# A change to a kernel

A Trainium2 kernel in raw Bass for eight cores. Each change is traced through the code before it is run; then its result is given, and at the end why.

## The inputs

From the reference program:

~~~python
kernel_name = 'mk_seq_postln_d1_jaxref_1024_ce3937'
def setup_inputs(seed: int = 0):
    np.random.seed(seed)
    _w = jnp.asarray
    def _L0_attn_setup():
        import jax, jax.numpy as jnp
        import numpy as np
        HEADS = 16
        NUM_CHUNKS = 8
        key = jax.random.key(seed)
        ks = jax.random.split(key, 6)
        B, T, C = (4, 4096, 1024)
        s = 1.0 / np.sqrt(C)
        x = jax.random.normal(ks[0], (B, T, C), jnp.float32)
        Wqkv = jax.random.normal(ks[1], (3 * C, C), jnp.float32) * s
        Wout = jax.random.normal(ks[2], (C, C), jnp.float32) * s
        bout = jnp.zeros((C,), jnp.float32)
        Wl1 = jax.random.normal(ks[3], (64, 1), jnp.float32)
        bl1 = jnp.zeros((64,), jnp.float32)
        Wl2 = jax.random.normal(ks[4], (HEADS, 64), jnp.float32) * 0.125
        bl2 = jnp.zeros((HEADS,), jnp.float32)
        return dict(x=x, Wqkv=Wqkv, Wout=Wout, bout=bout, Wl1=Wl1, bl1=bl1, Wl2=Wl2, bl2=bl2)
    _L0_attn_in = _L0_attn_setup()
    def _L0_ffn_setup():
        import jax, jax.numpy as jnp
        import numpy as np
        E = 8
        key = jax.random.key(seed)
        k0, k1, k2, k3 = jax.random.split(key, 4)
        B, S, H, F = (4, 4096, 1024, 4096)
        x = jax.random.normal(k0, (B, S, H), jnp.float32)
        Wr = jax.random.normal(k1, (E, H), jnp.float32) * 0.02
        W1 = jax.random.normal(k2, (E, H, F), jnp.float32) * 0.02
        b1 = jnp.zeros((E, F), jnp.float32)
        W2 = jax.random.normal(k3, (E, F, H), jnp.float32) * 0.02
        b2 = jnp.zeros((E, H), jnp.float32)
        return {'x': x, 'Wr': Wr, 'W1': W1, 'b1': b1, 'W2': W2, 'b2': b2}
    _L0_ffn_in = _L0_ffn_setup()
    _d = {
        "L0_attn_x": _L0_attn_in["x"],
        "L0_attn_Wqkv": _L0_attn_in["Wqkv"],
        "L0_attn_Wout": _L0_attn_in["Wout"],
        "L0_attn_bout": _L0_attn_in["bout"],
        "L0_attn_Wl1": _L0_attn_in["Wl1"],
        "L0_attn_bl1": _L0_attn_in["bl1"],
        "L0_attn_Wl2": _L0_attn_in["Wl2"],
        "L0_attn_bl2": _L0_attn_in["bl2"],
        "L0_ffn_Wr": _L0_ffn_in["Wr"],
        "L0_ffn_W1": _L0_ffn_in["W1"],
        "L0_ffn_b1": _L0_ffn_in["b1"],
        "L0_ffn_W2": _L0_ffn_in["W2"],
        "L0_ffn_b2": _L0_ffn_in["b2"],
    }
    _x0 = _d["L0_attn_x"]
    _d["L0_attn_x"] = jax.random.normal(jax.random.fold_in(jax.random.key(seed), 1), (8, 2048, 1024), dtype=_x0.dtype)
    del _x0
    return _d
~~~

## The kernel

This version passes the check below. Parts that the changes do not touch are left out, as marked.

~~~python
import numpy as np
import ml_dtypes
import concourse.bass as bass
import concourse.mybir as mybir
from concourse.bass_utils import run_bass_kernel_spmd
F32 = mybir.dt.float32
BF16 = mybir.dt.bfloat16
I32 = mybir.dt.int32
AF = mybir.ActivationFunctionType
ALU = mybir.AluOpType
AX = mybir.AxisListType
T = 2048
C = 1024
H = 16
FF = 4096
NE = 8
EPS = 1e-5
MAGIC = 0x5F1FFFF9
K1 = 0.703952253
K2 = 2.38924456
NP = 32
NU = 64
NT = 16
HS = 70
SEM_NAMES = (
    "cst", "lc", "c_id", "bout_in", "b2_in", "pos", "iota", "logpos", "h1", "small",
    "lam_mm", "lam", "lamb_mm", "lamb",
    "tr_mm", "tr_out", "b6_mm", "b6_out", "b7_mm", "b7_out", "sc_mm", "av_mm", "av_out",
    "mx", "ex", "rc", "psc", "xb", "bn", "mv", "lnv", "rs", "nw", "nrm", "nrmb",
    "h_mm", "gelu", "y_mm", "z2", "rt_mm", "rt_sb", "rtt_mm", "rsm", "rex", "p7", "nmr",
    "x1id", "xb2", "bn2", "mv2", "lnv2", "rs2", "nrm2",
) + tuple(f"wq{j}" for j in range(8)) + tuple(f"wk{j}" for j in range(8)) \
  + tuple(f"wv{n}" for n in range(4)) + tuple(f"wo{n}" for n in range(4)) \
  + tuple(f"xt{b}{n}" for b in range(2) for n in range(4)) \
  + tuple(f"lam_st{i}" for i in range(4)) + tuple(f"lam_in{i}" for i in range(4)) \
  + tuple(f"xr_in{i}" for i in range(6)) + tuple(f"z_st{i}" for i in range(6)) \
  + tuple(f"w1img{i}" for i in range(4)) + tuple(f"w2img{i}" for i in range(8)) \
  + tuple(f"w1_in{i}" for i in range(4)) + tuple(f"w2_in{i}" for i in range(8)) \
  + tuple(f"x1_in{i}" for i in range(2)) + tuple(f"out{i}" for i in range(4))
WO_HS = [23 + 2 * w for w in range(16)] + [57, 59, 61, 63, 64, 65, 66, 67]
WO_BY_HS = {i: w for w, i in enumerate(WO_HS)}
# ... lines 42 to 45 left out
SLOT = [(t + 2) % 6 for t in range(NT)]
TURN = [SLOT[:t].count(SLOT[t]) for t in range(NT)]
def x_chunk_at(i):
    s, r = divmod(i - 2, 16)
    return (s + 1, r // 2) if 1 <= s <= 2 and r in (0, 2, 4, 6) else None
TR_USERS = []
B6_USERS = []
B7_USERS = []
for i in range(HS):
    g, odd = divmod(i, 2)
    if i >= 6:
        TR_USERS.append(("t", i - 6))
    if not odd:
        if g < NP:
            B6_USERS.append(("q", g))
            B7_USERS.append(("k", g))
    else:
        if g == 0:
            B6_USERS.append(("v", 0))
        if g + 1 < NP:
            B6_USERS.append(("v", g + 1))
    if i in WO_BY_HS:
        B7_USERS.append(("wo", WO_BY_HS[i]))
    if i in X1_BY_HS:
        TR_USERS.append(("x1", X1_BY_HS[i]))
B7_USERS += [("wo", w) for w in range(24, 32)]
TR_USERS += [("x1", t) for t in range(11, 16)]
TR_AT = {b: n + 1 for n, b in enumerate(TR_USERS)}
B6_AT = {b: n + 1 for n, b in enumerate(B6_USERS)}
B7_AT = {b: n + 1 for n, b in enumerate(B7_USERS)}
def build_nc():
    nc = bass.Bass("TRN2", target_bir_lowering=False, dynamic_dma_scratch_size=16384)
    x_d = nc.dram_tensor("x", [T, C], F32, kind="ExternalInput")
    xt_d = nc.dram_tensor("xt", [4, 128, 4096], F32, kind="ExternalInput")
    wqk_d = nc.dram_tensor("wqk", [16, 128, 1024], F32, kind="ExternalInput")
    wv_d = nc.dram_tensor("wv", [4, 128, 2048], F32, kind="ExternalInput")
    wo_d = nc.dram_tensor("wo", [4, 128, 2048], F32, kind="ExternalInput")
    bout_d = nc.dram_tensor("bout", [C], F32, kind="ExternalInput")
    cst_d = nc.dram_tensor("cst", [128, 160], F32, kind="ExternalInput")
    lc_d = nc.dram_tensor("lc", [128, 344], F32, kind="ExternalInput")
    w1_d = nc.dram_tensor("w1", [C, FF], F32, kind="ExternalInput")
    w2_d = nc.dram_tensor("w2", [FF, C], F32, kind="ExternalInput")
    b2_d = nc.dram_tensor("b2", [C], F32, kind="ExternalInput")
    out_d = nc.dram_tensor("out", [T, C], F32, kind="ExternalOutput")
    w1img_d = nc.dram_tensor("w1img", [128, 32768], BF16, kind="Internal")
    w2img_d = nc.dram_tensor("w2img", [128, 32768], BF16, kind="Internal")
    lam_d = nc.dram_tensor("lamd", [H, T], F32, kind="Internal")
    z1_d = nc.dram_tensor("z1d", [T, C], F32, kind="Internal")
    ident_bf_d = nc.inline_tensor(np.eye(128, dtype=ml_dtypes.bfloat16), name="cidbf")
    A = nc.alloc_sbuf_tensor
    at = nc.alloc_sbuf_tensor_at
    identbf = A("identbf", [128, 128], BF16)
    cst = A("cst_sb", [128, 160], F32)
    wrT = A("wrT", [128, 64], BF16)
    mv = A("mv", [128, 32], F32)
    rstd = A("rstd", [128, 16], F32)
# ... lines 102 to 120 left out
    a_x1T = nc.lookup_mloc(x1T).addr
# ... lines 122 to 124 left out
    a_w2 = nc.lookup_mloc(w2sb).addr
    w1r = at("w1r", [128, 24576], BF16, offset=a_wq)
    xT = at("xT", [128, 8192], BF16, offset=a_h)
    qT = at("qT", [128, 2048], BF16, offset=a_h + 16384)
    kT = at("kT", [128, 2048], BF16, offset=a_h + 20480)
    vtok = at("vtok", [128, 4096], BF16, offset=a_h + 24576)
    pex = at("pex", [128, 4096], BF16, offset=a_w2)
    pts = at("pts", [128, 2048], BF16, offset=a_w2 + 8192)
    lams = at("lams", [128, 2048], F32, offset=a_w2 + 12288)
    x1bf = at("x1bf", [128, 2048], BF16, offset=a_w2 + 28672)
    woT = at("woT", [128, 8192], BF16, offset=a_w2 + 32768)
    aoT = at("aoT", [128, 8192], BF16, offset=a_w2 + 49152)
    xring = at("xring", [128, 4096], F32, offset=a_w1f)
    h1 = at("h1", [64, 2048], F32, offset=a_x1T)
    lamrow = at("lamrow", [16, 2048], F32, offset=a_x1T + 8192)
    iota = at("iota_sb", [64, 512], F32, offset=a_x1T + 16384)
    lc = at("lc_sb", [128, 344], F32, offset=a_x1T + 18432)
    wl1col, bl1col, bl2col, bl2rep = lc[0:64, 272:273], lc[0:64, 273:274], lc[0:16, 274:275], lc[:, 275:277]
    identf = cst[:, 32:160]
    sc_ps = nc.alloc_psum_tensor("sc_ps", [128, 2048], F32)
    tr_ps = nc.alloc_psum_tensor("tr_ps", [128, 1024], BF16)
    av_ps = nc.alloc_psum_tensor("av_ps", [128, 512], F32)
    b6_ps = nc.alloc_psum_tensor("b6_ps", [128, 512], F32)
    b7_ps = nc.alloc_psum_tensor("b7_ps", [128, 512], F32)
    y_ps = (tr_ps[:, :].bitcast(F32), av_ps[:, :], b6_ps[:, :], b7_ps[:, :])
    sem = {s: nc.alloc_semaphore(name=s) for s in SEM_NAMES}
    def ap(t, row, np_, p0, c0, *dims):
        return bass.AP(t, p0 * row + c0, [[row, np_], *[list(d) for d in dims]])
    def xa(t, jh=None):
        buf, o = (xring, SLOT[t] * 1024) if SLOT[t] < 4 else (xres, (SLOT[t] - 4) * 1024)
        if jh is None:
            return buf[:, o:o + 1024]
        return buf[:, o + jh * 512:o + jh * 512 + 512]
    def xf(t, jh=None):
        o = (t % 2) * 1024
        if jh is None:
            return xres[:, o:o + 1024]
        return xres[:, o + jh * 512:o + jh * 512 + 512]
    def rows(d, t):
        return bass.AP(d, t * 128 * 1024, [[1024, 128], [1, 1024]])
    def w1_at(f, cc):
        fb, f8 = divmod(f, 8)
        if fb == 3:
            return w1f[:, cc * 1024 + f8 * 128:cc * 1024 + f8 * 128 + 128]
        o = fb * 8192 + cc * 1024 + f8 * 128
        return w1r[:, o:o + 128]
    W2_PLACE = (0, 1, 2, 4, 5, 6, 7, 3)
    def w2_at(f, jh):
        o = W2_PLACE[f // 4] * 4096 + (f % 4) * 1024 + jh * 512
        return w2sb[:, o:o + 512]
    def sync_program(e):
        e.dma_start(cst[:, :], cst_d.ap()).then_inc(sem["cst"], 16)
        e.dma_start(identbf[:, :], ident_bf_d.ap()).then_inc(sem["c_id"], 16)
        for s in range(4):
            e.wait_ge(sem["lam"], s + 1)
            e.dma_start(bass.AP(lam_d, s * 512, [[T, 16], [1, 512]]),
                        ap(lamrow, 2048, 16, 0, s * 512, (1, 512))).then_inc(sem[f"lam_st{s}"], 16)
            if s == 0:
                e.wait_ge(sem["lam_st0"], 16)
                lam_load(e, 2)
                lam_load(e, 3)
        e.dma_start(bbc[:, :], bass.AP(bout_d, 0, [[0, 128], [1, 1024]])).then_inc(sem["bout_in"], 16)
        for s in range(1, 4):
            e.wait_ge(sem[f"lam_st{s}"], 16)
        for step in range(36):
            if step + 4 < NP:
                e.wait_ge(sem["b7_out"], B7_AT[("k", step)])
                lam_load(e, step + 4)
            if 5 <= step < 11:
                xa_load(e, step - 5)
            if step in Z1_STEP:
                z1_store(e, Z1_STEP[step])
            if step - 3 in Z1_STEP and Z1_STEP[step - 3] + 6 < NT:
                xa_load(e, Z1_STEP[step - 3] + 6)
            if step == 31:
                e.wait_ge(sem["b6_mm"], B6_AT[("v", 31)])
                e.wait_ge(sem["b7_mm"], B7_AT[("k", 31)])
                for fb in range(3):
                    e.wait_ge(sem[f"w1img{fb}"], 128)
                    e.dma_start(w1r[:, fb * 8192:fb * 8192 + 8192],
                                bass.AP(w1img_d, fb * 8192, [[32768, 128], [1, 8192]])).then_inc(sem[f"w1_in{fb}"], 16)
        for t in range(11, 14):
            z1_store(e, t)
# ... lines 208 to 210 left out
        e.wait_ge(sem["w1img3"], 128)
        e.dma_start(w1f[:, :], bass.AP(w1img_d, 3 * 8192, [[32768, 128], [1, 8192]])).then_inc(sem["w1_in3"], 16)
        z1_store(e, 14)
        e.wait_ge(sem["b7_mm"], B7_AT[("wo", 31)])
        for n in range(3, 7):
            w2_load(e, n)
        z1_store(e, 15)
        e.wait_ge(sem["xb"], 16)
        e.dma_start(bbc[:, :], bass.AP(b2_d, 0, [[0, 128], [1, 1024]])).then_inc(sem["b2_in"], 16)
        e.wait_ge(sem["tr_mm"], TR_AT[("x1", 15)])
        w2_load(e, 7)
# ... lines 222 to 231 left out
                e.wait_ge(sem[f"out{2 * (t % 2)}"], 16 * (t // 2 + 1))
                e.wait_ge(sem[f"out{2 * (t % 2) + 1}"], 16 * (t // 2 + 1))
                e.dma_start(xf(t), rows(z1_d, t + 2)).then_inc(sem[f"x1_in{t % 2}"], 16)
        for n in range(4):
            e.wait_ge(sem[f"out{n}"], 128)
        e.nop()
    def lam_load(e, g):
        s, p = divmod(g, 8)
        for hh in range(2):
            e.dma_start(ap(lams, 2048, 64, 64 * hh, (g % 4) * 512, (1, 512)),
                        bass.AP(lam_d, (2 * p + hh) * T + s * 512, [[0, 64], [1, 512]])).then_inc(sem[f"lam_in{g % 4}"], 16)
    def z1_store(e, t):
        e.wait_ge(sem["b7_out"], B7_AT[("wo", 2 * t + 1)])
        e.dma_start(rows(z1_d, t), xa(t)).then_inc(sem[f"z_st{SLOT[t]}"], 16)
    def xa_load(e, t):
        if t >= 6:
            e.wait_ge(sem["nrm"], t - 5)
            e.wait_ge(sem[f"z_st{SLOT[t]}"], 16 * TURN[t])
        e.dma_start(xa(t), rows(x_d, t)).then_inc(sem[f"xr_in{SLOT[t]}"], 16)
    def w2_load(e, n):
        e.wait_ge(sem[f"w2img{n}"], 64)
        e.dma_start(w2sb[:, W2_PLACE[n] * 4096:W2_PLACE[n] * 4096 + 4096],
                    bass.AP(w2img_d, n * 4096, [[32768, 128], [1, 4096]])).then_inc(sem[f"w2_in{n}"], 16)
    def xt_load(e, s, n):
        o = (s % 2) * 4096 + n * 1024
        e.dma_start(xT[:, o:o + 1024], bass.AP(xt_d, s * 128 * 4096 + n * 1024, [[4096, 128], [1, 1024]])).then_inc(
            sem[f"xt{s % 2}{n}"], 16)
    def wq_load(e, j):
        e.dma_start(wqkvT[:, j * 1024:j * 1024 + 1024], bass.AP(wqk_d, j * 128 * 1024, [[1024, 128], [1, 1024]])).then_inc(
            sem[f"wq{j}"], 16)
    def wk_load(e, j):
        e.dma_start(wqkvT[:, (8 + j) * 1024:(8 + j) * 1024 + 1024],
                    bass.AP(wqk_d, (8 + j) * 128 * 1024, [[1024, 128], [1, 1024]])).then_inc(sem[f"wk{j}"], 16)
    def wv_load(e, n):
        e.dma_start(wqkvT[:, 16384 + n * 2048:16384 + n * 2048 + 2048],
                    bass.AP(wv_d, n * 128 * 2048, [[2048, 128], [1, 2048]])).then_inc(sem[f"wv{n}"], 16)
    def wo_load(e, n):
        e.dma_start(woT[:, n * 2048:n * 2048 + 2048],
                    bass.AP(wo_d, n * 128 * 2048, [[2048, 128], [1, 2048]])).then_inc(sem[f"wo{n}"], 16)
    def gpsimd_program(e):
        wq_load(e, 0)
        e.iota(iota[:, :], [[1, 512]], base=0, channel_multiplier=0,
               allow_small_or_imprecise_dtypes=True).then_inc(sem["iota"], 1)
        for n in range(4):
            xt_load(e, 0, n)
# ... lines 277 to 293 left out
        for i in range(HS):
            g, odd = divmod(i, 2)
            u = i - 4
            if x_chunk_at(i) is not None:
                s, n = x_chunk_at(i)
                if n == 0:
                    e.wait_ge(sem["b6_mm"], B6_AT[("q", 8 * (s - 2) + 7)])
                    e.wait_ge(sem["b7_mm"], B7_AT[("k", 8 * (s - 2) + 7)])
                xt_load(e, s, n)
            if i in LN1_BY_HS:
                nmr_1(e, LN1_BY_HS[i])
            if 10 <= i < 62:
                image_dma(e, i - 10)
            if 0 <= u < NU:
                e.wait_ge(sem["rc"], u + 1)
                for j in range(4):
                    q = pex[:, (u % 4) * 1024 + j * 256:(u % 4) * 1024 + j * 256 + 256]
                    k = e.tensor_scalar(q, q, rr[:, (u % 2) * 4 + j:(u % 2) * 4 + j + 1], 1.0, ALU.mult, ALU.mult)
                k.then_inc(sem["psc"], 1)
            if i >= 17 and i % 4 == 1:
                add_bout(e, (i - 17) // 4)
        for t in range(14, 16):
            add_bout(e, t)
        e.wait_ge(sem["b7_out"], B7_AT[("k", 31)])
        e.wait_ge(sem["tr_mm"], TR_AT[("t", 63)])
        e.wait_ge(sem["av_mm"], 64)
        for f in range(12):
            e.dma_start(w2sb[:, f * 1024:f * 1024 + 1024],
                        bass.AP(w2_d, f * 128 * C, [[C, 128], [1, 1024]])).then_inc(sem[f"w2_in{f // 4}"], 16)
        for t in range(12, 16):
            nmr_1(e, t)
    def nmr_1(e, t):
        if t < 12:
            e.wait_ge(sem["rs"], t + 1)
        else:
            e.wait_ge(sem["nw"], 9 * (t - 11))
        e.tensor_scalar(nmr[:, t:t + 1], mv[:, 2 * t:2 * t + 1], rstd[:, t:t + 1], -1.0, ALU.mult, ALU.mult).then_inc(sem["nmr"], 1)
    def image_dma(e, n):
        if n < 32:
            fb, cc = divmod(n, 8)
            e.dma_start(bass.AP(w1img_d, fb * 8192 + cc * 1024, [[32768, 128], [1, 1024]]),
                        bass.AP(w1_d, cc * 128 * FF + fb * 1024, [[FF, 128], [1, 1024]])).then_inc(sem[f"w1img{fb}"], 16)
        else:
            f = n - 20
            e.dma_start(bass.AP(w2img_d, f * 1024, [[32768, 128], [1, 1024]]),
                        bass.AP(w2_d, f * 128 * C, [[C, 128], [1, 1024]])).then_inc(sem[f"w2img{f // 4}"], 16)
    def add_bout(e, t):
        if t == 0:
            e.wait_ge(sem["bout_in"], 16)
        e.wait_ge(sem[f"xr_in{SLOT[t]}"], 16 * (TURN[t] + 1))
        e.tensor_tensor(xa(t), xa(t), bbc[:, :], ALU.add).then_inc(sem["xb"], 1)
    def tensor_program(e):
        def mm(out, lhsT, rhs, start, stop):
            return e.matmul(out, lhsT, rhs, start=start, stop=stop, skip_group_check=True)
        def tr_bank(unit):
            if TR_AT[unit] > 1:
                e.wait_ge(sem["tr_out"], TR_AT[unit] - 1)
        def b6_bank(unit):
            if B6_AT[unit] > 1:
                e.wait_ge(sem["b6_out"], B6_AT[unit] - 1)
        def b7_bank(unit):
            if B7_AT[unit] > 1:
                e.wait_ge(sem["b7_out"], B7_AT[unit] - 1)
        def eight(dst, src):
            for cc in range(8):
                i = e.transpose(dst[:, cc * 128:cc * 128 + 128], src(cc), identbf[:, :])
            return i
        def x1_transpose(t):
            tr_bank(("x1", t))
            if t < 12:
                e.wait_ge(sem["nrm"], t + 1)
            else:
                e.wait_ge(sem["nrmb"], t - 11)
            o = (t % 2) * 1024
            eight(tr_ps, lambda cc: x1bf[:, o + cc * 128:o + cc * 128 + 128]).then_inc(sem["tr_mm"], 1)
        def xt_ready(s, n):
            e.wait_ge(sem[f"xt{s % 2}{n}"], 16 * (s // 2 + 1))
        def xT_at(s, cc, c0, n):
            o = (s % 2) * 4096 + cc * 512 + c0
            return xT[:, o:o + n]
        def q_unit(g):
            s, p = divmod(g, 8)
            b6_bank(("q", g))
            if s == 0:
                e.wait_ge(sem[f"wq{p}"], 16)
            for cc in range(8):
                if p == 0 and cc % 2 == 0:
                    xt_ready(s, cc // 2)
                i = mm(b6_ps[:, :], wqkvT[:, p * 1024 + cc * 128:p * 1024 + cc * 128 + 128], xT_at(s, cc, 0, 512), cc == 0, cc == 7)
            i.then_inc(sem["b6_mm"], 1)
        def k_unit(g):
            s, p = divmod(g, 8)
            b7_bank(("k", g))
            if s == 0:
                e.wait_ge(sem[f"wk{p}"], 16)
            for cc in range(8):
                o = (8 + p) * 1024 + cc * 128
                i = mm(b7_ps[:, :], wqkvT[:, o:o + 128], xT_at(s, cc, 0, 512), cc == 0, cc == 7)
            i.then_inc(sem["b7_mm"], 1)
        def v_unit(m):
            s, r = divmod(m, 8)
# ... lines 395 to 414 left out
        def wo_unit(w):
            s, r = divmod(w, 8)
            tt, jh = divmod(r, 2)
            b7_bank(("wo", w))
            if r == 0:
                e.wait_ge(sem["av_out"], 16 * s + 16)
            for cc in range(8):
                if w < 2 and cc % 4 == 0:
                    e.wait_ge(sem[f"wo{2 * jh + cc // 4}"], 16)
                o = (s % 2) * 4096 + cc * 512 + tt * 128
                i = mm(b7_ps[:, :], aoT[:, o:o + 128], woT[:, jh * 4096 + cc * 512:jh * 4096 + cc * 512 + 512], cc == 0, cc == 7)
            i.then_inc(sem["b7_mm"], 1)
        def score_unit(u):
            g, c = divmod(u, 2)
            e.wait_ge(sem["b6_out"], B6_AT[("q", g)])
            e.wait_ge(sem["b7_out"], B7_AT[("k", g)])
            if u >= 2:
                e.wait_ge(sem["ex"], u - 1)
            else:
                e.wait_ge(sem["lam"], 4)
            o = (g % 4) * 512 + c * 256
            for qb in range(2):
                for hh in range(2):
                    i = mm(sc_ps[:, (u % 2) * 1024 + hh * 512 + qb * 256:(u % 2) * 1024 + hh * 512 + qb * 256 + 256],
                           ap(qT, 2048, 64, 64 * hh, o + qb * 128, (1, 128)),
                           ap(kT, 2048, 64, 64 * hh, o, (1, 256)), True, True)
            i.then_inc(sem["sc_mm"], 1)
        def p_transpose(u):
            tr_bank(("t", u))
            e.wait_ge(sem["psc"], u + 1)
            if u == 0:
                e.wait_ge(sem["c_id"], 16)
            for hh in range(2):
                for kb in range(2):
                    for qb in range(2):
                        o = (u % 4) * 1024 + (hh * 2 + qb) * 256 + kb * 128
                        d = (hh * 2 + kb) * 256 + qb * 128
                        i = e.transpose(tr_ps[:, d:d + 128], pex[:, o:o + 128], identbf[:, :])
            i.then_inc(sem["tr_mm"], 1)
        def av_unit(u):
# ... lines 455 to 457 left out
            if u:
                e.wait_ge(sem["av_out"], u)
            e.wait_ge(sem["b6_out"], B6_AT[("v", 4 * n + 2 * c + 1 if n else 2 * (g // 2) + c)])
            for kb in range(2):
                for hh in range(2):
# ... lines 463 to 482 left out
        def y_unit(gi, tt, jh):
# ... lines 484 to 488 left out
            for f in range(32):
                if n < 2 and f % 4 == 0:
                    e.wait_ge(sem[f"w2_in{f // 4}"], 64 if f < 12 else 16)
                if tt == 0 and jh == 0:
                    e.wait_ge(sem["gelu"], 32 * gi + f + 1)
# ... lines 494 to 497 left out
        def router_scores():
            e.wait_ge(sem["tr_out"], TR_AT[("x1", 15)])
            e.wait_ge(sem["b7_out"], B7_AT[("wo", 31)])
            e.wait_ge(sem["small"], 1)
            for cc in range(8):
                for s in range(4):
                    i = mm(ap(b7_ps, 512, 8, 32 * s, 0, (1, 512)), wrT[:, cc * 8:cc * 8 + 8],
                           x1T[:, s * 4096 + cc * 512:s * 4096 + cc * 512 + 512], cc == 0, cc == 7)
            i.then_inc(sem["rt_mm"], 1)
        def router_back():
            e.wait_ge(sem["rt_sb"], 1)
            e.wait_ge(sem["cst"], 16)
            for tt in range(4):
                i = e.transpose(b6_ps[:, tt * 128:tt * 128 + 128], lsc[:, tt * 128:tt * 128 + 128], identf)
            i.then_inc(sem["rtt_mm"], 1)
        def lam_unit(s):
            e.wait_ge(sem["h1"], s + 1)
            if s >= 2:
                e.wait_ge(sem["lamb"], s - 1)
            i = mm(ap(sc_ps, 2048, 16, 0, s * 512, (1, 512)), lc[0:64, 0:16], h1[:, s * 512:s * 512 + 512], True, True)
            i.then_inc(sem["lam_mm"], 1)
        def lam_rows(p):
            mm(sc_ps[:, (2 + p) * 512:(2 + p) * 512 + 512], lc[0:64, 16 + p * 128:16 + p * 128 + 128], h1[:, 0:512], True, True).then_inc(
                sem["lamb_mm"], 1)
        e.wait_ge(sem["lc"], 16)
        e.wait_ge(sem["h1"], 1)
        lam_rows(0)
        lam_rows(1)
        lam_unit(0)
        for i in range(HS):
            g, odd = divmod(i, 2)
            u = i - 4
            if 0 <= u < NU:
                score_unit(u)
            if not odd and g < NP:
                q_unit(g)
            if odd:
                if g == 0:
                    v_unit(0)
                if g + 1 < NP:
                    v_unit(g + 1)
            if 0 <= u - 2 < NU:
                p_transpose(u - 2)
            if not odd:
                if g == 0:
                    lam_unit(1)
                if g < NP:
                    k_unit(g)
                if g == 0:
                    lam_unit(2)
                    lam_unit(3)
            if i in WO_BY_HS:
                wo_unit(WO_BY_HS[i])
            if 0 <= u - 2 < NU:
                av_unit(u - 2)
            if i in X1_BY_HS:
                x1_transpose(X1_BY_HS[i])
# ... lines 555 to 576 left out
    def scalar_program(e):
        e.dma_start(lc[:, :], lc_d.ap()).then_inc(sem["lc"], 16)
        e.wait_ge(sem["pos"], 2)
        e.wait_ge(sem["iota"], 1)
        e.activation(h1[:, 0:512], iota[:, :], AF.Ln, bias=posb[0:64, 0:1], scale=1.0).then_inc(sem["logpos"], 1)
        e.wait_ge(sem["lc"], 16)
        e.wait_ge(sem["logpos"], 1)
        e.activation(h1[:, 0:512], h1[:, 0:512], AF.Relu, bias=bl1col, scale=wl1col).then_inc(sem["h1"], 1)
        for s in range(1, 4):
            e.activation(h1[:, s * 512:s * 512 + 512], iota[:, :], AF.Ln, bias=posb[0:64, s:s + 1], scale=1.0).then_inc(sem["logpos"], 1)
        e.wait_ge(sem["logpos"], 4)
        for s in range(1, 4):
            e.activation(h1[:, s * 512:s * 512 + 512], h1[:, s * 512:s * 512 + 512], AF.Relu,
                         bias=bl1col, scale=wl1col).then_inc(sem["h1"], 1)
        for p in range(2):
            e.wait_ge(sem["lamb_mm"], p + 1)
            e.activation(lams[:, p * 512:p * 512 + 512], sc_ps[:, (2 + p) * 512:(2 + p) * 512 + 512], AF.Sigmoid,
                         bias=bl2rep[:, p:p + 1], scale=1.0).then_inc(sem["lamb"], 1)
        for s in range(4):
            e.wait_ge(sem["lam_mm"], s + 1)
            e.activation(lamrow[:, s * 512:s * 512 + 512], ap(sc_ps, 2048, 16, 0, s * 512, (1, 512)), AF.Sigmoid,
                         bias=bl2col, scale=1.0).then_inc(sem["lam"], 1)
            if s == 0:
                q_out(e, 0)
        for i in range(HS):
            g, odd = divmod(i, 2)
            u = i - 4
            if i in LN1_BY_HS:
                rstd_rows(e, LN1_BY_HS[i])
            if 0 <= u < NU:
                e.wait_ge(sem["mx"], u + 1)
                if u >= 4:
                    e.wait_ge(sem["tr_mm"], TR_AT[("t", u - 4)])
                if u >= 2:
                    e.wait_ge(sem["rc"], u - 1)
                exp_part(e, u, 0)
# ... lines 613 to 647 left out
    def rstd_rows(e, t):
        e.wait_ge(sem["mv"], t + 1)
        e.activation(lnt[:, 2:3], mv[:, 2 * t + 1:2 * t + 2], AF.Ln, bias=posb[:, 4:5], scale=1.0).then_inc(sem["lnv"], 1)
        e.wait_ge(sem["lnv"], t + 1)
        e.activation(rstd[:, t:t + 1], lnt[:, 2:3], AF.Exp, scale=-0.5).then_inc(sem["rs"], 1)
    def ln1_act(e, t):
        e.wait_ge(sem["nmr"], t + 1)
        if t >= 2:
            e.wait_ge(sem["tr_mm"], TR_AT[("x1", t - 2)])
        e.activation(x1bf[:, (t % 2) * 1024:(t % 2) * 1024 + 1024], xa(t), AF.Identity, bias=nmr[:, t:t + 1],
                     scale=rstd[:, t:t + 1]).then_inc(sem["nrm"], 1)
    def rstd_out(e, t):
        e.wait_ge(sem["mv2"], t + 1)
        e.activation(lnt[:, 2:3], mv2[:, (t % 2) * 2 + 1:(t % 2) * 2 + 2], AF.Ln, bias=posb[:, 4:5], scale=1.0).then_inc(sem["lnv2"], 1)
        e.wait_ge(sem["lnv2"], t - 11)
        e.activation(rs2[:, t % 2:t % 2 + 1], lnt[:, 2:3], AF.Exp, scale=-0.5).then_inc(sem["rs2"], 1)
    def gelu(e, n):
        gi, f = divmod(n, 32)
        e.wait_ge(sem["h_mm"], n + 1)
        if gi and f == 0:
            e.wait_ge(sem["y_mm"], 8 * gi)
        if n == 0:
            e.wait_ge(sem["sc_mm"], 64)
            e.wait_ge(sem["cst"], 16)
        if n == 24:
            e.wait_ge(sem["av_mm"], 64)
        e.activation(hT[:, f * 512:f * 512 + 512], sc_ps[:, (n % 4) * 512:(n % 4) * 512 + 512], AF.Gelu,
                     bias=cst[:, f:f + 1], scale=1.0).then_inc(sem["gelu"], 1)
    def exp_part(e, u, j):
        b = (u % 2) * 4 + j
        return e.activation(pex[:, (u % 4) * 1024 + j * 256:(u % 4) * 1024 + j * 256 + 256],
                            sc_ps[:, (u % 2) * 1024 + j * 256:(u % 2) * 1024 + j * 256 + 256], AF.Exp,
                            bias=nm[:, b:b + 1], scale=1.0, accum_out=sm[:, b:b + 1])
    def q_out(e, g):
        e.wait_ge(sem["b6_mm"], B6_AT[("q", g)])
        if g >= 4:
            e.wait_ge(sem["sc_mm"], 2 * (g - 4) + 2)
        e.mul(qT[:, (g % 4) * 512:(g % 4) * 512 + 512], b6_ps[:, :], 0.125).then_inc(sem["b6_out"], 1)
    def v_out(e, m):
        n, tt = divmod(m, 4)
        e.wait_ge(sem["b6_mm"], B6_AT[("v", m)])
        if n >= 2 and tt == 0:
            e.wait_ge(sem["av_mm"], 8 * (n - 2) + 8)
        if m < 4:
            a, half = divmod(m, 2)
            e.copy(ap(vtok, 4096, 128, 0, half * 1024 + a * 256, (512, 2), (1, 256)),
                   ap(b6_ps, 512, 128, 0, 0, (256, 2), (1, 256))).then_inc(sem["b6_out"], 1)
        else:
            o = (n % 2) * 2048 + tt * 512
            e.copy(vtok[:, o:o + 512], b6_ps[:, :]).then_inc(sem["b6_out"], 1)
    def av_out(e, u):
        g, c = divmod(u, 2)
        s, p = divmod(g, 8)
        e.wait_ge(sem["av_mm"], u + 1)
        if s >= 2 and p == 0 and c == 0:
            e.wait_ge(sem["b7_mm"], B7_AT[("wo", 8 * (s - 2) + 7)])
        o = (s % 2) * 4096 + p * 512 + c * 256
        e.copy(aoT[:, o:o + 256], av_ps[:, 0:256]).then_inc(sem["av_out"], 1)
    def x1_rows(e, t):
        e.wait_ge(sem[f"x1_in{t % 2}"], 16 * (t // 2 + 1))
        e.activation(xf(t), xf(t), AF.Identity, bias=nmr[:, t:t + 1], scale=rstd[:, t:t + 1]).then_inc(sem["x1id"], 1)
    def vector_program(e):
        for s in range(4):
            k = e.memset(posb[:, s:s + 1], 512.0 * s + 1.0)
        k.then_inc(sem["pos"], 1)
        e.memset(posb[:, 4:5], EPS)
        e.memset(lsc[:, :], 0.0).then_inc(sem["pos"], 1)
        e.wait_ge(sem["lc"], 16)
        e.tensor_copy(wrT[:, :], lc[:, 280:344]).then_inc(sem["small"], 1)
        for i in range(HS):
            g, odd = divmod(i, 2)
            u = i - 4
            if 0 <= u < NU:
                e.wait_ge(sem["sc_mm"], u + 1)
                e.tensor_reduce(nm[:, (u % 2) * 4:(u % 2) * 4 + 4],
                                ap(sc_ps, 2048, 128, 0, (u % 2) * 1024, (256, 4), (1, 256)),
                                AX.X, ALU.max, negate=True).then_inc(sem["mx"], 1)
            if 0 <= u - 2 < NU:
                v = u - 2
                e.wait_ge(sem["tr_mm"], TR_AT[("t", v)])
                if v >= 2:
                    e.wait_ge(sem["av_mm"], v - 1)
                e.tensor_copy(pts[:, (v % 2) * 1024:(v % 2) * 1024 + 1024], tr_ps[:, :]).then_inc(sem["tr_out"], 1)
            if not odd:
                if g < NP:
                    k_out(e, g)
            if i in WO_BY_HS:
                z1_half(e, WO_BY_HS[i])
            if 0 <= u < NU:
                e.wait_ge(sem["ex"], u + 1)
                if u >= 2:
                    e.wait_ge(sem["psc"], u - 1)
                e.reciprocal(rr[:, (u % 2) * 4:(u % 2) * 4 + 4], sm[:, (u % 2) * 4:(u % 2) * 4 + 4]).then_inc(sem["rc"], 1)
# ... lines 741 to 753 left out
        x1_out(e, 15)
        router_out(e)
        for t in range(NT):
            ln2_tile(e, t)
    def eight_of(t):
        return t[:, :].rearrange("p (a b) -> p a b", a=8)
    def k_out(e, g):
        e.wait_ge(sem["b7_mm"], B7_AT[("k", g)])
        if g < 2:
            e.wait_ge(sem["lamb"], g + 1)
        else:
            e.wait_ge(sem[f"lam_in{g % 4}"], 32 * (g // 4 + (1 if g % 4 >= 2 else 0)))
        if g >= 4:
            e.wait_ge(sem["sc_mm"], 2 * (g - 4) + 2)
        e.tensor_tensor(kT[:, (g % 4) * 512:(g % 4) * 512 + 512], b7_ps[:, :], lams[:, (g % 4) * 512:(g % 4) * 512 + 512],
                        ALU.mult).then_inc(sem["b7_out"], 1)
    def z1_half(e, w):
        t, jh = divmod(w, 2)
        e.wait_ge(sem["b7_mm"], B7_AT[("wo", w)])
        e.wait_ge(sem["xb"], t + 1)
        e.tensor_tensor(xa(t, jh), b7_ps[:, :], xa(t, jh), ALU.add).then_inc(sem["b7_out"], 1)
    def z1_stats(e, w):
        t, jh = divmod(w, 2)
        e.wait_ge(sem["b7_out"], B7_AT[("wo", w)])
        if t:
            e.wait_ge(sem["mv"], t)
        e.bn_stats(bns[:, jh * 6:jh * 6 + 6], xa(t, jh)).then_inc(sem["bn"], 1)
        if jh:
            e.wait_ge(sem["bn"], w + 1)
            e.bn_aggr(mv[:, 2 * t:2 * t + 2], bns[:, 0:12]).then_inc(sem["mv"], 1)
# ... lines 784 to 797 left out
    def ln1_rows(e, t):
        e.wait_ge(sem["mv"], t + 1)
        rsqrt(e, 9 * (t - 12), mv[:, 2 * t + 1:2 * t + 2], rstd[:, t:t + 1])
        e.wait_ge(sem["nw"], 9 * (t - 12) + 9)
        e.wait_ge(sem["tr_mm"], TR_AT[("x1", t - 2)])
        e.tensor_scalar(x1bf[:, (t % 2) * 1024:(t % 2) * 1024 + 1024], xa(t), mv[:, 2 * t:2 * t + 1], rstd[:, t:t + 1],
                        ALU.subtract, ALU.mult).then_inc(sem["nrmb"], 1)
    def x1_out(e, t):
        s, tt = divmod(t, 4)
        e.wait_ge(sem["tr_mm"], TR_AT[("x1", t)])
        e.tensor_copy(ap(x1T, 16384, 128, 0, s * 4096 + tt * 128, (512, 8), (1, 128)), eight_of(tr_ps)).then_inc(sem["tr_out"], 1)
    def router_out(e):
        e.wait_ge(sem["rt_mm"], 1)
        e.tensor_copy(lsc[:, :], b7_ps[:, :]).then_inc(sem["rt_sb"], 1)
        e.wait_ge(sem["rtt_mm"], 1)
        logits = ap(b6_ps, 512, 128, 0, 0, (128, 4), (32, 4), (1, 8))
# ... lines 814 to 816 left out
        e.wait_ge(sem["rsm"], 1)
        e.tensor_tensor(ex, logits, ap(rst, 48, 128, 0, 0, (4, 4), (1, 4), (0, 8)), ALU.subtract).then_inc(sem["rsm"], 1)
        e.wait_ge(sem["rex"], 1)
        e.tensor_reduce(s, ex, AX.X, ALU.add).then_inc(sem["rsm"], 1)
        e.wait_ge(sem["rsm"], 3)
        e.reciprocal(r, s).then_inc(sem["rsm"], 1)
        e.wait_ge(sem["rsm"], 4)
        e.tensor_tensor(p7[:, :], r, ap(lsc, 512, 128, 0, 7, (8, 16)), ALU.mult).then_inc(sem["p7"], 1)
    def ln2_tile(e, t):
        gi, tt = divmod(t, 4)
        p = p7[:, tt * 4 + gi:tt * 4 + gi + 1]
        if t == 0:
            e.wait_ge(sem["b2_in"], 16)
            e.wait_ge(sem["p7"], 1)
        e.wait_ge(sem["x1id"], t + 1)
        e.scalar_tensor_tensor(xf(t), bbc[:, :], p, xf(t), ALU.mult, ALU.add).then_inc(sem["xb2"], 1)
        e.wait_ge(sem["xb2"], t + 1)
        for jh in range(2):
            e.wait_ge(sem["y_mm"], 2 * t + jh + 1)
            e.scalar_tensor_tensor(xf(t, jh), y_ps[(2 * t + jh) % 4], p, xf(t, jh), ALU.mult, ALU.add).then_inc(sem["z2"], 1)
            e.wait_ge(sem["z2"], 2 * t + jh + 1)
            if t:
                e.wait_ge(sem["mv2"], t)
            e.bn_stats(bns[:, 12 + jh * 6:18 + jh * 6], xf(t, jh)).then_inc(sem["bn2"], 1)
        m = mv2[:, (t % 2) * 2:(t % 2) * 2 + 2]
        r = rs2[:, t % 2:t % 2 + 1]
        e.wait_ge(sem["bn2"], 2 * t + 2)
        e.bn_aggr(m, bns[:, 12:24]).then_inc(sem["mv2"], 1)
        e.wait_ge(sem["mv2"], t + 1)
        if t < 12:
            rsqrt(e, 36 + 9 * t, m[:, 1:2], r)
            e.wait_ge(sem["nw"], 36 + 9 * t + 9)
        else:
            e.wait_ge(sem["rs2"], t - 11)
        for jh in range(2):
            e.tensor_scalar(xf(t, jh), xf(t, jh), m[:, 0:1], r, ALU.subtract, ALU.mult).then_inc(sem["nrm2"], 1)
    with nc.Block() as block, nc.allow_low_precision(
            reason="bf16 matmul operands by design; fp32 accumulation stays in PSUM"):
        @block.tensor
        def _(eng):
            tensor_program(eng)
        @block.vector
        def _(eng):
            vector_program(eng)
        @block.scalar
        def _(eng):
            scalar_program(eng)
        @block.gpsimd
        def _(eng):
            gpsimd_program(eng)
        @block.sync
        def _(eng):
            sync_program(eng)
    return nc
_NC_CACHE = None
def kernel(L0_attn_x, L0_attn_Wqkv, L0_attn_Wout, L0_attn_bout, L0_attn_Wl1,
# ... lines 873 to 876 left out
    wqkv = np.asarray(L0_attn_Wqkv, np.float32)
    wout = np.asarray(L0_attn_Wout, np.float32)
    wr = np.asarray(L0_ffn_Wr, np.float32)
    bl2 = np.asarray(L0_attn_bl2, np.float32)
    wl2 = np.asarray(L0_attn_Wl2, np.float32)
    cst = np.concatenate([np.asarray(L0_ffn_b1, np.float32)[NE - 1].reshape(32, 128).T,
                          np.eye(128, dtype=np.float32)], axis=1)
    lc = np.zeros((128, 344), np.float32)
    lc[0:64, 0:16] = wl2.T
    lc[0:64, 16:272] = np.repeat(wl2[0:4], 64, axis=0).T
    lc[0:64, 272] = np.asarray(L0_attn_Wl1, np.float32)[:, 0]
    lc[0:64, 273] = np.asarray(L0_attn_bl1, np.float32)
    lc[0:16, 274] = bl2
    lc[:, 275:277] = np.repeat(bl2[0:4].reshape(2, 2), 64, axis=1).T
    lc[:, 280:344] = wr.reshape(NE, 8, 128).transpose(2, 1, 0).reshape(128, 64)
    common = {
        "wqk": np.ascontiguousarray(wqkv[:2 * C].reshape(16, 128, 8, 128).transpose(0, 3, 2, 1).reshape(16, 128, 1024)),
        "wv": np.ascontiguousarray(np.concatenate([
            wqkv[2 * C:2 * C + 512].reshape(2, 256, 8, 128).transpose(0, 3, 2, 1).reshape(2, 128, 2048),
            wqkv[2 * C + 512:].reshape(512, 2, 4, 128).transpose(1, 3, 2, 0).reshape(2, 128, 2048)], axis=0)),
        "wo": np.ascontiguousarray(wout.reshape(2, 512, 2, 4, 128).transpose(0, 2, 4, 3, 1).reshape(4, 128, 2048)),
        "bout": np.ascontiguousarray(np.asarray(L0_attn_bout, np.float32)),
        "cst": np.ascontiguousarray(cst),
# ... lines 900 to 912 left out
~~~

## The check

Each version is built for the chip and then run in the instruction-level simulator with its race detector on. The run must end, and the outputs must be finite and agree with the reference within bounds. A version can fail by a data race, a semaphore race, a deadlock, NaN or inf, wrong values, a read of memory that it has not written, or a refusal by the build. The simulator fills memory that was never written with NaN and refuses most reads of bytes that still belong to an earlier tile.

## Change 1, to the kernel above

~~~diff
--- before.py
+++ after.py
@@ -24,7 +24,7 @@
 HS = 70
 SEM_NAMES = (
     "cst", "lc", "c_id", "bout_in", "b2_in", "pos", "iota", "logpos", "h1", "small",
-    "lam_mm", "lam", "lamb_mm", "lamb",
+    "lam_mm", "lam", "lam0", "lsplit", "c_sel",
     "tr_mm", "tr_out", "b6_mm", "b6_out", "b7_mm", "b7_out", "sc_mm", "av_mm", "av_out",
     "mx", "ex", "rc", "psc", "xb", "bn", "mv", "lnv", "rs", "nw", "nrm", "nrmb",
     "h_mm", "gelu", "y_mm", "z2", "rt_mm", "rt_sb", "rtt_mm", "rsm", "rex", "p7", "nmr",
@@ -32,7 +32,7 @@
 ) + tuple(f"wq{j}" for j in range(8)) + tuple(f"wk{j}" for j in range(8)) \
   + tuple(f"wv{n}" for n in range(4)) + tuple(f"wo{n}" for n in range(4)) \
   + tuple(f"xt{b}{n}" for b in range(2) for n in range(4)) \
-  + tuple(f"lam_st{i}" for i in range(4)) + tuple(f"lam_in{i}" for i in range(4)) \
+  + tuple(f"lam_in{i}" for i in range(4)) \
   + tuple(f"xr_in{i}" for i in range(6)) + tuple(f"z_st{i}" for i in range(6)) \
   + tuple(f"w1img{i}" for i in range(4)) + tuple(f"w2img{i}" for i in range(8)) \
   + tuple(f"w1_in{i}" for i in range(4)) + tuple(f"w2_in{i}" for i in range(8)) \
@@ -58,7 +58,7 @@
     if not odd:
         if g < NP:
             B6_USERS.append(("q", g))
-            B7_USERS.append(("k", g))
+            B7_USERS += [("l", g), ("k", g)]
     else:
         if g == 0:
             B6_USERS.append(("v", 0))
@@ -82,15 +82,18 @@
     wo_d = nc.dram_tensor("wo", [4, 128, 2048], F32, kind="ExternalInput")
     bout_d = nc.dram_tensor("bout", [C], F32, kind="ExternalInput")
     cst_d = nc.dram_tensor("cst", [128, 160], F32, kind="ExternalInput")
-    lc_d = nc.dram_tensor("lc", [128, 344], F32, kind="ExternalInput")
+    lc_d = nc.dram_tensor("lc", [128, 88], F32, kind="ExternalInput")
     w1_d = nc.dram_tensor("w1", [C, FF], F32, kind="ExternalInput")
     w2_d = nc.dram_tensor("w2", [FF, C], F32, kind="ExternalInput")
     b2_d = nc.dram_tensor("b2", [C], F32, kind="ExternalInput")
     out_d = nc.dram_tensor("out", [T, C], F32, kind="ExternalOutput")
     w1img_d = nc.dram_tensor("w1img", [128, 32768], BF16, kind="Internal")
     w2img_d = nc.dram_tensor("w2img", [128, 32768], BF16, kind="Internal")
-    lam_d = nc.dram_tensor("lamd", [H, T], F32, kind="Internal")
     z1_d = nc.dram_tensor("z1d", [T, C], F32, kind="Internal")
+    sel_np = np.zeros((64, 8, 2, 64), dtype=ml_dtypes.bfloat16)
+    for j in range(48):
+        sel_np[j, (j % 16) // 2, j % 2, :] = 1.0
+    sel_d = nc.inline_tensor(sel_np.reshape(64, 1024), name="csel")
     ident_bf_d = nc.inline_tensor(np.eye(128, dtype=ml_dtypes.bfloat16), name="cidbf")
     A = nc.alloc_sbuf_tensor
     at = nc.alloc_sbuf_tensor_at
@@ -130,7 +133,9 @@
     vtok = at("vtok", [128, 4096], BF16, offset=a_h + 24576)
     pex = at("pex", [128, 4096], BF16, offset=a_w2)
     pts = at("pts", [128, 2048], BF16, offset=a_w2 + 8192)
-    lams = at("lams", [128, 2048], F32, offset=a_w2 + 12288)
+    lams = at("lams", [128, 1024], F32, offset=a_w2 + 12288)
+    lamq = at("lamq", [64, 2048], BF16, offset=a_w2 + 20480)
+    sel = at("sel", [64, 1024], BF16, offset=a_w2 + 24576)
     x1bf = at("x1bf", [128, 2048], BF16, offset=a_w2 + 28672)
     woT = at("woT", [128, 8192], BF16, offset=a_w2 + 32768)
     aoT = at("aoT", [128, 8192], BF16, offset=a_w2 + 49152)
@@ -138,8 +143,11 @@
     h1 = at("h1", [64, 2048], F32, offset=a_x1T)
     lamrow = at("lamrow", [16, 2048], F32, offset=a_x1T + 8192)
     iota = at("iota_sb", [64, 512], F32, offset=a_x1T + 16384)
-    lc = at("lc_sb", [128, 344], F32, offset=a_x1T + 18432)
-    wl1col, bl1col, bl2col, bl2rep = lc[0:64, 272:273], lc[0:64, 273:274], lc[0:16, 274:275], lc[:, 275:277]
+    lc = at("lc_sb", [128, 88], F32, offset=a_x1T + 18432)
+    lhi = at("lhi", [16, 2048], BF16, offset=a_x1T + 20480)
+    lmid = at("lmid", [16, 2048], BF16, offset=a_x1T + 24576)
+    llo = at("llo", [16, 2048], BF16, offset=a_x1T + 28672)
+    wl1col, bl1col, bl2col = lc[0:64, 16:17], lc[0:64, 17:18], lc[0:16, 18:19]
     identf = cst[:, 32:160]
     sc_ps = nc.alloc_psum_tensor("sc_ps", [128, 2048], F32)
     tr_ps = nc.alloc_psum_tensor("tr_ps", [128, 1024], BF16)
@@ -175,22 +183,17 @@
     def sync_program(e):
         e.dma_start(cst[:, :], cst_d.ap()).then_inc(sem["cst"], 16)
         e.dma_start(identbf[:, :], ident_bf_d.ap()).then_inc(sem["c_id"], 16)
+        e.dma_start(sel[:, :], sel_d.ap()).then_inc(sem["c_sel"], 16)
+        e.wait_ge(sem["lam0"], 1)
         for s in range(4):
-            e.wait_ge(sem["lam"], s + 1)
-            e.dma_start(bass.AP(lam_d, s * 512, [[T, 16], [1, 512]]),
-                        ap(lamrow, 2048, 16, 0, s * 512, (1, 512))).then_inc(sem[f"lam_st{s}"], 16)
-            if s == 0:
-                e.wait_ge(sem["lam_st0"], 16)
-                lam_load(e, 2)
-                lam_load(e, 3)
+            e.wait_ge(sem["lsplit"], 4 * s + 4)
+            for n, part in enumerate((lhi, lmid, llo)):
+                e.dma_start(ap(lamq, 2048, 16, 16 * n, s * 512, (1, 512)),
+                            ap(part, 2048, 16, 0, s * 512, (1, 512))).then_inc(sem[f"lam_in{s}"], 16)
         e.dma_start(bbc[:, :], bass.AP(bout_d, 0, [[0, 128], [1, 1024]])).then_inc(sem["bout_in"], 16)
-        for s in range(1, 4):
-            e.wait_ge(sem[f"lam_st{s}"], 16)
         for step in range(36):
-            if step + 4 < NP:
+            if 5 <= step < 11:
                 e.wait_ge(sem["b7_out"], B7_AT[("k", step)])
-                lam_load(e, step + 4)
-            if 5 <= step < 11:
                 xa_load(e, step - 5)
             if step in Z1_STEP:
                 z1_store(e, Z1_STEP[step])
@@ -235,11 +238,6 @@
         for n in range(4):
             e.wait_ge(sem[f"out{n}"], 128)
         e.nop()
-    def lam_load(e, g):
-        s, p = divmod(g, 8)
-        for hh in range(2):
-            e.dma_start(ap(lams, 2048, 64, 64 * hh, (g % 4) * 512, (1, 512)),
-                        bass.AP(lam_d, (2 * p + hh) * T + s * 512, [[0, 64], [1, 512]])).then_inc(sem[f"lam_in{g % 4}"], 16)
     def z1_store(e, t):
         e.wait_ge(sem["b7_out"], B7_AT[("wo", 2 * t + 1)])
         e.dma_start(rows(z1_d, t), xa(t)).then_inc(sem[f"z_st{SLOT[t]}"], 16)
@@ -302,8 +300,8 @@
                 xt_load(e, s, n)
             if i in LN1_BY_HS:
                 nmr_1(e, LN1_BY_HS[i])
-            if 10 <= i < 62:
-                image_dma(e, i - 10)
+            if 14 <= i < 66:
+                image_dma(e, i - 14)
             if 0 <= u < NU:
                 e.wait_ge(sem["rc"], u + 1)
                 for j in range(4):
@@ -512,23 +510,26 @@
             i.then_inc(sem["rtt_mm"], 1)
         def lam_unit(s):
             e.wait_ge(sem["h1"], s + 1)
-            if s >= 2:
-                e.wait_ge(sem["lamb"], s - 1)
             i = mm(ap(sc_ps, 2048, 16, 0, s * 512, (1, 512)), lc[0:64, 0:16], h1[:, s * 512:s * 512 + 512], True, True)
             i.then_inc(sem["lam_mm"], 1)
-        def lam_rows(p):
-            mm(sc_ps[:, (2 + p) * 512:(2 + p) * 512 + 512], lc[0:64, 16 + p * 128:16 + p * 128 + 128], h1[:, 0:512], True, True).then_inc(
-                sem["lamb_mm"], 1)
+        def lam_rows(g):
+            s, p = divmod(g, 8)
+            b7_bank(("l", g))
+            if g == 0:
+                e.wait_ge(sem["c_sel"], 16)
+            if p == 0:
+                e.wait_ge(sem[f"lam_in{s}"], 48)
+            mm(b7_ps[:, :], sel[:, p * 128:p * 128 + 128], lamq[:, s * 512:s * 512 + 512], True, True).then_inc(sem["b7_mm"], 1)
         e.wait_ge(sem["lc"], 16)
         e.wait_ge(sem["h1"], 1)
-        lam_rows(0)
-        lam_rows(1)
         lam_unit(0)
         for i in range(HS):
             g, odd = divmod(i, 2)
             u = i - 4
             if 0 <= u < NU:
                 score_unit(u)
+            if not odd and 0 < g < NP:
+                lam_rows(g)
             if not odd and g < NP:
                 q_unit(g)
             if odd:
@@ -541,6 +542,7 @@
             if not odd:
                 if g == 0:
                     lam_unit(1)
+                    lam_rows(0)
                 if g < NP:
                     k_unit(g)
                 if g == 0:
@@ -588,21 +590,20 @@
         for s in range(1, 4):
             e.activation(h1[:, s * 512:s * 512 + 512], h1[:, s * 512:s * 512 + 512], AF.Relu,
                          bias=bl1col, scale=wl1col).then_inc(sem["h1"], 1)
-        for p in range(2):
-            e.wait_ge(sem["lamb_mm"], p + 1)
-            e.activation(lams[:, p * 512:p * 512 + 512], sc_ps[:, (2 + p) * 512:(2 + p) * 512 + 512], AF.Sigmoid,
-                         bias=bl2rep[:, p:p + 1], scale=1.0).then_inc(sem["lamb"], 1)
         for s in range(4):
             e.wait_ge(sem["lam_mm"], s + 1)
             e.activation(lamrow[:, s * 512:s * 512 + 512], ap(sc_ps, 2048, 16, 0, s * 512, (1, 512)), AF.Sigmoid,
                          bias=bl2col, scale=1.0).then_inc(sem["lam"], 1)
             if s == 0:
                 q_out(e, 0)
+        lam_out(e, 0)
         for i in range(HS):
             g, odd = divmod(i, 2)
             u = i - 4
             if i in LN1_BY_HS:
                 rstd_rows(e, LN1_BY_HS[i])
+            if not odd and 0 < g < NP:
+                lam_out(e, g)
             if 0 <= u < NU:
                 e.wait_ge(sem["mx"], u + 1)
                 if u >= 4:
@@ -678,6 +679,11 @@
         return e.activation(pex[:, (u % 4) * 1024 + j * 256:(u % 4) * 1024 + j * 256 + 256],
                             sc_ps[:, (u % 2) * 1024 + j * 256:(u % 2) * 1024 + j * 256 + 256], AF.Exp,
                             bias=nm[:, b:b + 1], scale=1.0, accum_out=sm[:, b:b + 1])
+    def lam_out(e, g):
+        e.wait_ge(sem["b7_mm"], B7_AT[("l", g)])
+        if g >= 2:
+            e.wait_ge(sem["b7_out"], B7_AT[("k", g - 2)])
+        e.copy(lams[:, (g % 2) * 512:(g % 2) * 512 + 512], b7_ps[:, :]).then_inc(sem["b7_out"], 1)
     def q_out(e, g):
         e.wait_ge(sem["b6_mm"], B6_AT[("q", g)])
         if g >= 4:
@@ -712,8 +718,11 @@
         k.then_inc(sem["pos"], 1)
         e.memset(posb[:, 4:5], EPS)
         e.memset(lsc[:, :], 0.0).then_inc(sem["pos"], 1)
+        e.memset(lamq[:, :], 0.0).then_inc(sem["lam0"], 1)
         e.wait_ge(sem["lc"], 16)
-        e.tensor_copy(wrT[:, :], lc[:, 280:344]).then_inc(sem["small"], 1)
+        e.tensor_copy(wrT[:, :], lc[:, 24:88]).then_inc(sem["small"], 1)
+        for s in range(4):
+            lam_split(e, s)
         for i in range(HS):
             g, odd = divmod(i, 2)
             u = i - 4
@@ -757,15 +766,23 @@
             ln2_tile(e, t)
     def eight_of(t):
         return t[:, :].rearrange("p (a b) -> p a b", a=8)
+    def lam_split(e, s):
+        o = s * 512
+        row, hi, mid, lo = (t[:, o:o + 512] for t in (lamrow, lhi, lmid, llo))
+        e.wait_ge(sem["lam"], s + 1)
+        e.tensor_copy(hi, row).then_inc(sem["lsplit"], 1)
+        e.wait_ge(sem["lsplit"], 4 * s + 1)
+        e.tensor_tensor(row, row, hi, ALU.subtract).then_inc(sem["lsplit"], 1)
+        e.wait_ge(sem["lsplit"], 4 * s + 2)
+        e.tensor_copy(mid, row).then_inc(sem["lsplit"], 1)
+        e.wait_ge(sem["lsplit"], 4 * s + 3)
+        e.tensor_tensor(lo, row, mid, ALU.subtract).then_inc(sem["lsplit"], 1)
     def k_out(e, g):
         e.wait_ge(sem["b7_mm"], B7_AT[("k", g)])
-        if g < 2:
-            e.wait_ge(sem["lamb"], g + 1)
-        else:
-            e.wait_ge(sem[f"lam_in{g % 4}"], 32 * (g // 4 + (1 if g % 4 >= 2 else 0)))
+        e.wait_ge(sem["b7_out"], B7_AT[("l", g)])
         if g >= 4:
             e.wait_ge(sem["sc_mm"], 2 * (g - 4) + 2)
-        e.tensor_tensor(kT[:, (g % 4) * 512:(g % 4) * 512 + 512], b7_ps[:, :], lams[:, (g % 4) * 512:(g % 4) * 512 + 512],
+        e.tensor_tensor(kT[:, (g % 4) * 512:(g % 4) * 512 + 512], b7_ps[:, :], lams[:, (g % 2) * 512:(g % 2) * 512 + 512],
                         ALU.mult).then_inc(sem["b7_out"], 1)
     def z1_half(e, w):
         t, jh = divmod(w, 2)
@@ -881,14 +898,12 @@
     wl2 = np.asarray(L0_attn_Wl2, np.float32)
     cst = np.concatenate([np.asarray(L0_ffn_b1, np.float32)[NE - 1].reshape(32, 128).T,
                           np.eye(128, dtype=np.float32)], axis=1)
-    lc = np.zeros((128, 344), np.float32)
+    lc = np.zeros((128, 88), np.float32)
     lc[0:64, 0:16] = wl2.T
-    lc[0:64, 16:272] = np.repeat(wl2[0:4], 64, axis=0).T
-    lc[0:64, 272] = np.asarray(L0_attn_Wl1, np.float32)[:, 0]
-    lc[0:64, 273] = np.asarray(L0_attn_bl1, np.float32)
-    lc[0:16, 274] = bl2
-    lc[:, 275:277] = np.repeat(bl2[0:4].reshape(2, 2), 64, axis=1).T
-    lc[:, 280:344] = wr.reshape(NE, 8, 128).transpose(2, 1, 0).reshape(128, 64)
+    lc[0:64, 16] = np.asarray(L0_attn_Wl1, np.float32)[:, 0]
+    lc[0:64, 17] = np.asarray(L0_attn_bl1, np.float32)
+    lc[0:16, 18] = bl2
+    lc[:, 24:88] = wr.reshape(NE, 8, 128).transpose(2, 1, 0).reshape(128, 64)
     common = {
         "wqk": np.ascontiguousarray(wqkv[:2 * C].reshape(16, 128, 8, 128).transpose(0, 3, 2, 1).reshape(16, 128, 1024)),
         "wv": np.ascontiguousarray(np.concatenate([
~~~

### Trace

1. Hunks in diff order.
 - `SEM_NAMES`: `lamb_mm`, `lamb` and `lam_st*` go; `lam0`, `lsplit`, `c_sel` come.
 - `B7_USERS`: each even half-step now adds `("l", g), ("k", g)`, so every later `B7_AT` shifts.
 - DRAM: `lc_d` becomes [128, 88]; `lam_d` goes; the inline `sel_d` [64, 1024] BF16 comes.
 - SBUF: `lams` is halved; `lamq`, `sel`, `lhi`, `lmid`, `llo` are new; the `lc` columns move.
 - Sync: loads `sel`, then copies three split parts per s into `lamq`; `lam_load` goes.
 - GpSimd: `image_dma` starts at i = 14 instead of 10.
 - Tensor: `lam_rows(g)` now writes `b7_ps`, placed before `q_unit` for g > 0, and between `lam_unit(1)` and `k_unit(0)` for g = 0.
 - Scalar: `lam_out(e, 0)` after the lambda loop, `lam_out(e, g)` in the main loop.
 - Vector: memset of `lamq`, `lam_split` for four s; `k_out` reads `lams` by g % 2.
 - Host: `lc` is packed to match.

2. SBUF ranges over `a_w2`. `lams` is 1024 × 4 = 4096 bytes, 12288 to 16384. `lamq` is 2048 × 2 = 4096 bytes, 20480 to 24576. `sel` is 2048 bytes, 24576 to 26624, and `x1bf` starts at 28672. Over `a_x1T`: `lc` runs 18432 to 18784, then `lhi` 20480, `lmid` 24576, `llo` 28672 to 32768. `x1T` is indexed with a row of 16384 BF16 elements, which is 32768 bytes. None of these ranges overlap.

3. Matmul operands of `lam_rows`: `sel[:, p*128:p*128+128]` is [64, 128] and `lamq[:, s*512:...]` is [64, 512], both BF16 from partition 0; the output is 512 fp32 columns, one bank. Are partitions 48 to 63 of `lamq` written? The memset `e.memset(lamq[:, :], 0.0)` covers all 64 rows, and Sync waits `lam0` before overwriting rows 0 to 47. The tensor wait `lam_in{s} >= 48` is the full count of three DMAs of 16, so it can pass only when all three have landed. `sel_np[j, (j % 16) // 2, j % 2, :]` picks head 2p + hh for the hi, mid and lo rows alike. The values would be right.

4. The new vector chain: `lam_split(s)` waits `lam >= s + 1`, then each of its dependent operations waits `lsplit` at 4s + 1, 4s + 2, 4s + 3. These waits are needed, since the Trainium skill's VectorE page says the DRAIN does not make a same-engine read-after-write safe. Sync waits `4 * s + 4`. The inputs all start at partition 0, in one quadrant. This part holds.

5. Bank numbering. `B7_USERS` starts ("l",0)=1, ("k",0)=2, ("l",1)=3, ("k",1)=4. The tensor order at i = 0 is `lam_rows(0)`, `k_unit(0)`; at i = 2 it is `lam_rows(1)`, `k_unit(1)`. For odd i = 23 the `wo` user follows k of g = 11, as in the list. Half-steps 64 and 66 have g ≥ 32 and no l or k. The order agrees. Scalar and Vector both increment `b7_out`, yet every bank user waits for all earlier releases, so the increments are serialised.

6. First trip on the tensor queue. Before the loop: `lam_unit(0)` gives `lam_mm` = 1. At i = 0: `q_unit(0)`, then `lam_unit(1)` gives `lam_mm` = 2, then `lam_rows(0)`. `b7_bank(("l", 0))` issues no wait, because `B7_AT` = 1. `c_sel` comes from Sync. `lam_in0 >= 48` needs `lsplit >= 4`, which needs `lam >= 1`, which Scalar gives from `lam_mm` = 1. So `lam_rows(0)` can run, and `b7_mm` = 1.

7. Next on the tensor queue: `k_unit(0)`. Its `b7_bank(("k", 0))` has `B7_AT[("k", 0)]` = 2, so it is `e.wait_ge(sem["b7_out"], 1)`. In the old code this user was number 1 and waited for nothing. Who makes `b7_out` reach 1? The only candidates in the printed code are `lam_out`, `k_out` and `z1_half`. `k_out(0)` waits `b7_mm >= 2`, which follows `k_unit(0)`; `z1_half(0)` is later still. That leaves `lam_out(e, 0)`.

8. Where does Scalar issue `lam_out(e, 0)`? It stands at the indentation of the loop, after it:
 `for s in range(4): e.wait_ge(sem["lam_mm"], s + 1) ...`
 With s = 0 passing on `lam_mm` = 1, then `q_out(e, 0)` on `b6_mm` = 1, then s = 1 passing on `lam_mm` = 2. At s = 2 it waits `lam_mm >= 3`. Can that be met while `k_unit(0)` is held? `lam_mm` 3 comes from `lam_unit(2)`, and the tensor program has
 `k_unit(g)` and only then `if g == 0: lam_unit(2); lam_unit(3)`.

9. So the cycle stands: Tensor, at `k_unit(0)`, waits `b7_out >= 1`; that increment is in `lam_out(e, 0)`; Scalar reaches it only after `lam_mm >= 3` and 4; those increments come from `lam_unit(2)` and `lam_unit(3)`, behind `k_unit(0)` on Tensor. Each engine runs its own stream in order and stops at its wait. TensorE's pull-ahead concerns LDWEIGHTS only; the skill's page on it says MATMULs start in program order, so `lam_unit(2)` cannot pass. In the old code `lam_unit(2)` waited for `lamb`, which Scalar gave before this loop, and `k_unit(0)` needed no release, so nothing closed the circle.

10. Could an unseen line break it? The omitted scalar lines 613 to 647 come after `exp_part` inside the main loop, behind the stuck wait. The omitted tensor lines 455 to 497 are inside functions, and 555 to 576 follow `x1_transpose` inside or after the main loop. Neither lies between the two stuck points.

11. The remaining places, briefly. `lams` slot g % 2: `lam_out` waits `b7_out` at `("k", g - 2)`, so reuse is ordered. `k_out` waits `b7_out >= B7_AT[("l", g)]` before reading it. `score_unit` still waits `lam >= 4` before the first use of `sc_ps`. `image_dma` runs n = 0 to 51 as before, within `HS`. In Sync the wait for `("k", step)` stays ahead of `xa_load` for steps 5 to 10. The `lc` slices 16, 17, 18 and 24:88 match the host's packing.

12. Weighing: no other fault appeared, and the circle of step 9 depends on no timing. Forecast: the run stops near its start, with Tensor waiting on `b7_out` at `k_unit(0)`, Scalar waiting on `lam_mm` at s = 2, and Vector waiting on `lam` at `lam_split(2)`; a deadlock.

Verdict before the run: it deadlocks (chance of passing: 2 in 100).

### Result

The version deadlocked.

~~~text
DeadlockException: Deadlock detected!
simulate(): machine quiescent with 5 timeline(s) still parked — deadlock:
  Core 0: ACT waits for PE, PE waits for ACT.
  Core 0: ACT is stuck at I-7034 (EventSemaphore, just before kernel.py:595): lam_mm (Sem110) is 2 and must be >= 3. PE I-100 (Matmult, kernel.py:345) would add 1, but comes 11 instructions after I-89, where PE is stuck; 1 more instruction would add to it.
  Core 0: PE is stuck at I-89 (EventSemaphore, just before kernel.py:345): b7_out (Sem120) is 0 and must be >= 1. ACT I-7039 (TensorCopy, kernel.py:686) would add 1, but comes 5 instructions after I-7034, where ACT is stuck; 95 more instructions would add to it.
  Core 0: DVE is stuck at I-5506 (EventSemaphore, just before kernel.py:773): lam (Sem111) is 2 and must be >= 3. ACT I-7035 (Activation, kernel.py:595) would add 1, but comes 1 instruction after I-7034, where ACT is stuck; 1 more instruction would add to it.
  Core 0: PL is stuck at I-8294 (EventSemaphore, just before kernel.py:309): rc (Sem126) is 0 and must be >= 1. DVE I-5534 (Reciprocal, kernel.py:749) would add 1, but comes 28 instructions after I-5506, where DVE is stuck; 63 more instructions would add to it.
  Core 0: SP is stuck at I-8772 (EventSemaphore, just before kernel.py:191): lsplit (Sem113) is 8 and must be >= 12. DVE I-5507 (TensorCopy, kernel.py:773) would add 1, but comes 1 instruction after I-5506, where DVE is stuck; 7 more instructions would add to it.
~~~

## Trying a fix

Steps 7 to 9 found this fault. PE at I-89 is `k_unit(0)` with b7_out 0, needing 1 from ACT I-7039, `lam_out(e, 0)`; ACT at I-7034 has lam_mm 2, needing 3 from PE I-100. The release must precede ACT's wait for 3. Moving it there keeps PE's order unchanged.

~~~diff
--- before.py
+++ after.py
@@ -597,5 +597,5 @@
             if s == 0:
                 q_out(e, 0)
-        lam_out(e, 0)
+                lam_out(e, 0)
         for i in range(HS):
             g, odd = divmod(i, 2)
~~~

After the move, `lam_out(e, 0)` needs only `lam_rows(0)`, whose chain through Sync and `lam_split(0)` needs `lam` = 1, already given. It releases `k_unit(0)`, so `lam_unit(2)` and `lam_unit(3)` follow. Later pairs alternate l and k without a circle. The remaining risk is a fault hidden behind the first one, such as reuse of `lhi`, `lmid`, `llo` or `lamq`; the printed waits order those, so a pass is likely. Chance of passing: 88 in 100.

The patched version passed the check.

The pass confirms that the cycle is gone and that it hid no second fault that this check sees; the patched version was not run on a chip. The patch cures it with no new semaphore wait. It adds an order: ACT now waits for the split and copy of s = 0 before its sigmoids for s = 1 to 3. "The release must precede ACT's wait for 3" is too strong: `lam_unit(2)` and `lam_unit(3)` ahead of `lam_rows(0)` would also break this cycle. That the later pairs run without a circle rests partly on left-out lines of the scalar loop, where the other bank releases stand; only the pass settles it.

## Why change 1 failed

The deciding rule comes from the code: a stream stops at its wait, so a release that stands behind a wait cannot feed what that wait depends on. The Trainium skill's TensorE page allows only LDWEIGHTS to be pulled ahead, while MATMULs keep program order, so a chip would hang as well (not run). Before the change, `k_unit(0)` was the first user of its bank and needed no release.

The trace in hindsight. The forecast was right. Steps 7 to 9 decided it: the shifted `B7_AT`, the single possible releaser, and its place behind `lam_mm >= 3`. The stuck points of step 12 match the message for PE, ACT and DVE.

Recounted: ("l",0)=1 and ("k",0)=2; `lams` 12288 to 16384; `lamq` to 24576; `llo` to 32768; `lam_in` 3 × 16 = 48.

Step 10 turned on left-out lines only to show that none lies between the stuck points, which the message bears out. Its list misses tensor lines 395 to 414, which are inside functions too. Step 11 says that `score_unit` waits `lam >= 4` before the first use of `sc_ps`; that holds for its own first use only, since `lam_unit` writes `sc_ps` earlier. The pass of the patched version bears out the closures of steps 2 to 5 and 11 in the simulator, as those lines are kept; the patch moves only the call `lam_out(e, 0)`.

To carry over. When a new user is put into the order of a shared PSUM bank, find which instruction releases it, and check that every wait ahead of that release on its engine can be met without any work that stands behind the bank's next user.
